# A change to a kernel

A Trainium2 kernel in Tile for eight cores. Each change is traced through the code before it is run; then its result is given, and at the end why.

## The inputs

From the reference program:

~~~python
kernel_name = 'mk_vit_tower_d1_tok_img768_r4_cad461'
~~~

The reference program's inputs, by name, type and shape, before any split over the cores:

~~~text
x: bfloat16 [64, 3, 96, 96]
L0_tok_ln1_g: bfloat16 [768]
L0_tok_ln1_b: bfloat16 [768]
L0_tok_W_lin: bfloat16 [768, 192]
L0_tok_b_lin: bfloat16 [192]
L0_tok_ln2_g: bfloat16 [192]
L0_tok_ln2_b: bfloat16 [192]
L0_tok_pos_embedding: bfloat16 [1, 37, 192]
L0_tok_cls_token: bfloat16 [1, 1, 192]
L0_attn_Wq: bfloat16 [192, 512]
L0_attn_Wk: bfloat16 [192, 512]
L0_attn_Wv: bfloat16 [192, 768]
L0_attn_Wrk: bfloat16 [32, 512]
L0_attn_r_w_bias: bfloat16 [8, 64]
L0_attn_r_r_bias: bfloat16 [8, 64]
L0_attn_Wo: bfloat16 [768, 192]
L0_attn_bo: bfloat16 [192]
L0_ffn_Wg: bfloat16 [192, 8]
L0_ffn_W1: bfloat16 [8, 192, 768]
L0_ffn_b1: bfloat16 [8, 768]
L0_ffn_W2: bfloat16 [8, 768, 192]
L0_ffn_b2: bfloat16 [8, 192]
~~~

## The kernel

This version passes the check below. Parts that the changes do not touch are left out, as marked.

~~~python
import numpy as np
import concourse.bass as bass
from concourse import mybir
f32 = mybir.dt.float32
bf16 = mybir.dt.bfloat16
u32 = mybir.dt.uint32
i32 = mybir.dt.int32
f16 = mybir.dt.float16
Act = mybir.ActivationFunctionType
Alu = mybir.AluOpType
AX = mybir.AxisListType
NB, T, D = 8, 37, 192
NT = NB * T
GRP = [(0, 3), (3, 3), (6, 2)]
CAP = int(1.25 * 64 * T * 2 / 8)
NREL = 2 * T - 1
ND = 1
NS = 8 - ND
def input_shard_spec():
    return {"x": (("core_a", "core_b", "hbm"), None, None, None)}
def _consts():
    import ml_dtypes
# ... lines 23 to 48 left out
def kernel(tc, ins, outs):
# ... lines 50 to 55 left out
    RP = 8 * NREL
    rd = nc.dram_tensor("rel_scratch", [4, 128, RP], bf16)
    hd = nc.dram_tensor("h2_scratch", [NT, D], f32)
    nc.scalar.preload_act_table_set("natural_log_exp_and_others")
    from contextlib import ExitStack
    with ExitStack() as es:
        cp = es.enter_context(tc.sbuf_pool(name="cp", bufs=1))
        wk = es.enter_context(tc.sbuf_pool(name="wk", bufs=2))
        sm = es.enter_context(tc.sbuf_pool(name="sm", bufs=3))
# ... lines 65 to 70 left out
        def pmid(shape, dt, name):
            return pm_.tile(shape, dt, name=name)
        def persist(shape, dt, name):
            return cp.tile(shape, dt, name=name)
        def mmt(shape, name, dt=f32):
            return pp.tile(shape, dt, name=name, tag="mm", bufs=7)
        XN = [pa.tile([48, 1536], bf16, name=f"xn{c}") for c in range(3)]
        XW = [pa.tile([48, 6, 256], bf16, name=f"xw{c}") for c in range(3)]
        Wf = pa.tile([128, 2, 3, D], bf16, name="wlin")
# ... lines 80 to 82 left out
        ROWS = persist([42, D], bf16, "rows")
# ... lines 84 to 94 left out
        def xload(c, eng):
            base = x[0:1]
            eng.dma_start(out=XN[c][:], in_=bass.AP(base.tensor, base.offset + c * 9216, [[27648, NB], [1536, 6], [1, 1536]]))
# ... lines 98 to 106 left out
        for i, key in ((38, "L0_tok_ln2_b"), (39, "L0_attn_bo"), (40, "L0_tok_ln2_g"), (41, "L0_tok_b_lin")):
            (nc.scalar if i % 2 else nc.sync).dma_start(out=ROWS[i:i + 1], in_=ins[key][:].unsqueeze(0))
        nc.sync.dma_start(out=Wrk[:], in_=ins["L0_attn_Wrk"][:, :])
        nc.sync.dma_start(out=Wq[:], in_=ins["L0_attn_Wq"][:].rearrange("(k p) n -> p k n", p=96))
# ... lines 111 to 116 left out
        for e in range(4):
            nc.sync.dma_start(out=W1[0:96, 2 * e:2 * e + 2].rearrange("p e k n -> p (e k) n"), in_=ins["L0_ffn_W1"][2 * e:2 * e + 2].rearrange("e (k p) n -> p (e k) n", p=96))
        nc.sync.dma_start(out=W1[96:97, :, 0], in_=ins["L0_ffn_b1"][:, :].unsqueeze(0))
        identb = cb[:, 0:128]
        sel = [cb[0:42, 128 + 111 * i:128 + 111 * (i + 1)] for i in range(4)]
        peb = cb[0:32, 128 + 444:128 + 444 + NREL]
# ... lines 123 to 125 left out
        nc.vector.memset(wz[:], 0.0)
        epst = persist([128, 1], f32, "epst")
        nc.vector.memset(epst[:], 1e-5)
        XT = pa.tile([128, 6, NB, T], bf16, name="xtok")
        X2 = pa.tile([128, 6, NB, T], bf16, name="xsq")
        hnT = [pmid([96, 2, nb, 64], bf16, f"hnT{g}") for g, (b0, nb) in enumerate(GRP)]
        Q2 = [pmid([128, 4, nb, 64], bf16, f"q2{g}") for g, (b0, nb) in enumerate(GRP)]
        KZ = [pmid([128, 4, nb, 2, T], bf16, f"kz{g}") for g, (b0, nb) in enumerate(GRP)]
        rkZ = pmid([128, 4, 2, NREL], bf16, "rkz")
        RK = [pmid([128, 8, T], bf16, f"rk{j}") for j in range(4)]
        PP = [pmid([128, 8, 64], bf16, f"pp{j}") for j in range(4)]
        PL = persist([128, 3, 9], f32, "pl")
        xT = persist([97, 2, NT], bf16, "xT")
        GW = pa.tile([128, 6, D + 1], bf16, name="gw")
        nc.vector.memset(XT[:, :, :, 0:1], 0.0)
        nc.vector.memset(X2[:, :, :, 0:1], 0.0)
        pwarm = pp.tile([128, 512], f32, name="warm", tag="warm", bufs=1)
# ... lines 143 to 151 left out
        for c in range(3):
            nc.vector.tensor_scalar(out=GW[:, 2 * c, 0:D], in0=Wf[:, 0, c], scalar1=Glf[:, 0, c:c + 1], scalar2=None, op0=Alu.mult)
            nc.scalar.activation(GW[:, 2 * c + 1, 0:D], Wf[:, 1, c], Act.Copy, scale=Glf[:, 1, c:c + 1])
        for c in range(3):
            pt = mmt([128, 12, 48], "ps_xt", bf16)
            xw = XW[c][:].rearrange("p w (a q) -> p w a q", q=16)
            xs = XN[c][:].rearrange("p (a w q) -> p w a q", w=6, q=16)
            nc.vector.tensor_copy(xw[:, 0:4], xs[:, 0:4])
            nc.scalar.copy(xw[:, 4:6], xs[:, 4:6])
            for hh in range(2):
                for w in range(6):
                    nc.tensor.transpose(pt[:, hh * 6 + w, :], XW[c][:, w, hh * 128:hh * 128 + 128], identb[:48, :48])
            for hh in range(2):
                dst = XT[:, 2 * c + hh, :, 1:T].rearrange("p b (h w) -> p b h w", w=6)
                src = pt[:, hh * 6:hh * 6 + 6, :].rearrange("p w (b h) -> p b h w", h=6)
                if hh == 0:
                    nc.vector.tensor_copy(dst, src)
                else:
                    nc.scalar.copy(dst, src)
            nc.vector.tensor_tensor(out=X2[:, 2 * c:2 * c + 2], in0=XT[:, 2 * c:2 * c + 2], in1=XT[:, 2 * c:2 * c + 2], op=Alu.mult)
        pid = nc.gpsimd.partition_id()
        nc.gpsimd.dma_start(out=delta[:], in_=dl_d[bass.ds(pid, 1), :].broadcast_to([128, 8]))
        for g in range(3):
            nc.gpsimd.memset(KZ[g][0:64, :, :, 1, :], 0.0)
            nc.gpsimd.memset(KZ[g][64:128, :, :, 0, :], 0.0)
        identf = persist([128, 128], f32, "identf")
        nc.gpsimd.tensor_copy(identf[:], identb)
        rbf = persist([128, 2, 4], f32, "rbf")
        nc.gpsimd.tensor_copy(rbf[:], rb[:])
# ... lines 181 to 185 left out
            nc.gpsimd.memset(RK[j][32:64], 0.0)
            nc.gpsimd.memset(RK[j][96:128], 0.0)
            nc.gpsimd.memset(PP[j][:, :, T:64], 0.0)
        nc.gpsimd.memset(PL[:], 0.0)
        nc.gpsimd.memset(xT[96:97], 1.0)
        iota = persist([128, NT], f32, "iota")
        nc.gpsimd.iota(iota[:], pattern=[[1, NT]], base=0, channel_multiplier=0, allow_small_or_imprecise_dtypes=True)
        tri = [persist([128, NT], bf16, f"tri{g}") for g in range(3)]
        for g in range(3):
            nc.gpsimd.memset(tri[g][:], 1.0)
            nc.gpsimd.affine_select(out=tri[g][:], in_=tri[g][:], pattern=[[1, NT]], compare_op=Alu.is_gt, fill=0.0, base=-111 * g, channel_multiplier=-1)
        def rstd_of(var_ap, n, tag):
            l = sm.tile([128, 1], f32, name=f"ln_{tag}")
            nc.scalar.activation(l[:n], var_ap, Act.Ln, bias=epst[:n])
            yield
            r = sm.tile([128, 1], f32, name=f"rs_{tag}")
            ei = nc.scalar.activation(r[:n], l[:n], Act.Exp, scale=-0.5)
            if tag == "l4":
                e1s.append(ei)
            return r
        def heat(op, k=1):
            for _ in range(k):
                mm = nc.tensor.matmul(pwarm[:], lhsT=ones[:], rhs=wz[:], start=True, stop=True)
                tc.add_manual_dep(mm.ins, op.ins.name, mybir.DependencyInfo(mybir.DependencyClass.Sync, mybir.DependencyReason.DATA), reason="clock")
        def lnstats(src, n, tag):
            st = sm.tile([128, 6], f32, name=f"bs_{tag}")
            (heat if tag != 'l4' else (lambda o: None))(nc.vector.bn_stats(out=st[:n], in_=src))
            mv = sm.tile([128, 2], f32, name=f"mv_{tag}")
            yield
            nc.vector.bn_aggr(out=mv[:n], in_=st[:n])
            yield
            r = yield from rstd_of(mv[:n, 1:2], n, tag)
            return mv, r
        h = [persist([111, D], f32, f"h{g}") for g in range(3)]
        hb = [persist([111, D], f32, f"hb{g}") for g in range(3)]
        h2 = [persist([111, D], f32, f"h2{g}") for g in range(3)]
        V = [pmid([128, 768], bf16, f"v{j}") for j in range(4)]
        OT = [pmid([96, 8, nb * T], bf16, f"ot{g}") for g, (b0, nb) in enumerate(GRP)]
        RS = [pmid([128, 8, NREL], bf16, f"rs{j}") for j in range(4)]
# ... lines 225 to 227 left out
        PB = persist([111, D], f32, "pb")
        g2 = persist([111, D], f32, "g2")
        bo = persist([111, D], f32, "bo")
        def img(b):
            return (0, b) if b < 3 else (1, b - 3) if b < 6 else (2, b - 6)
        e1s = []
        def after(a, b):
            tc.add_manual_dep(a.ins, b.ins.name, mybir.DependencyInfo(mybir.DependencyClass.NoSync, mybir.DependencyReason.DATA), reason="order")
        def drive(gens):
            gens = list(gens)
            while gens:
                nxt = []
                for gen in gens:
                    try:
                        next(gen)
                        nxt.append(gen)
                    except StopIteration:
                        pass
                gens = nxt
        def delayed(gen, k):
            for _ in range(k):
                yield
            yield from gen
        def tables():
            ps = mmt([128, 4, NREL], "ps_rk")
            for m in range(4):
                nc.tensor.matmul(ps[:, m], lhsT=Wrk[:, m * 128:(m + 1) * 128], rhs=peb, start=True, stop=True)
            for c in range(2):
                nc.scalar.copy(rkZ[c * 64:c * 64 + 64, :, c, :], ps[c * 64:c * 64 + 64])
        def rows_s():
            ps = mmt([111, D], "ps_s")
            for j in range(6):
                nc.tensor.matmul(ps[:], lhsT=ones[:, 0:111], rhs=GW[:, j, 0:D], start=(j == 0), stop=(j == 5))
            nc.scalar.copy(s_bc[:], ps[:])
        def rows_c():
            ps = mmt([111, D], "ps_c")
            nc.tensor.matmul(ps[:], lhsT=sel[3], rhs=ROWS[:], start=True, stop=False)
            for j in range(6):
                nc.tensor.matmul(ps[:], lhsT=Bl[:, j % 2, j // 2:j // 2 + 1].broadcast_to([128, 111]), rhs=Wf[:, j % 2, j // 2], start=False, stop=(j == 5))
            nc.scalar.copy(c_bc[:], ps[:])
        def rows_b():
            for i, dst in enumerate((PB, g2, bo)):
                ps = mmt([111, D], "ps_row")
                nc.tensor.matmul(ps[:], lhsT=sel[i], rhs=ROWS[:], start=True, stop=True)
                nc.scalar.copy(dst[:], ps[:])
        def tok(g):
            b0, nb = GRP[g]
# ... lines 275 to 283 left out
            s1 = sm.tile([128, 1], f32, name="s1")
            nc.vector.tensor_scalar(out=s1[:n], in0=ps[:n, D:D + 1], scalar1=-1.0 / 768, scalar2=None, op0=Alu.mult)
            yield
            mq = sm.tile([128, 1], f32, name="mq1")
            nc.vector.tensor_tensor(out=mq[:n], in0=s1[:n], in1=s1[:n], op=Alu.mult)
            yield
            vr = sm.tile([128, 1], f32, name="vr1")
# ... lines 291 to 294 left out
            nm = sm.tile([128, 1], f32, name="nm1")
            nc.vector.tensor_tensor(out=nm[:n], in0=s1[:n], in1=rs[:n], op=Alu.mult)
            yield
            t1 = wk.tile([111, D], f32, name="t1", bufs=3)
            heat(nc.vector.scalar_tensor_tensor(out=t1[:n], in0=s_bc[:n], scalar=nm[:n], in1=c_bc[:n], op0=Alu.mult, op1=Alu.add))
            yield
            y = wk.tile([111, D], f32, name="y", bufs=3)
# ... lines 302 to 304 left out
            yn = wk.tile([111, D], f32, name="yn")
            heat(nc.vector.scalar_tensor_tensor(out=yn[:n], in0=y[:n], scalar=mv[:n, 0:1], in1=g2[:n], op0=Alu.subtract, op1=Alu.mult))
            yield
            heat(nc.vector.scalar_tensor_tensor(out=h[g][:n], in0=yn[:n], scalar=rs[:n], in1=PB[:n], op0=Alu.mult, op1=Alu.add))
            nc.gpsimd.tensor_tensor(out=hb[g][:n], in0=h[g][:n], in1=bo[:n], op=Alu.add)
            yield
            mv, rs = yield from lnstats(h[g][:n], n, "l3")
            hn = wk.tile([111, D], bf16, name="hn")
            nb_ = sm.tile([128, 1], f32, name="nb_")
            nc.vector.scalar_tensor_tensor(out=nb_[:n], in0=mv[:n, 0:1], scalar=-1.0, in1=rs[:n], op0=Alu.mult, op1=Alu.mult)
            yield
            nc.scalar.activation(hn[:n], h[g][:n], Act.Identity, bias=nb_[:n], scale=rs[:n])
            yield
            pt = mmt([96, 2, 128], "ps_hT", bf16)
            for k in range(2):
                nc.tensor.transpose(pt[:, k, 0:n], hn[:n, k * 96:(k + 1) * 96], identb[:n, :n])
            nc.vector.tensor_copy(hnT[g][:, :, :, 0:T], pt[:, :, 0:n].rearrange("p k (b t) -> p k b t", t=T))
        def q_(g):
            b0, nb = GRP[g]
            n = nb * T
            ps = mmt([128, 4, n], "ps_q")
            for m in range(4):
                for k in range(2):
                    lq = nc.tensor.matmul(ps[:, m], lhsT=Wq[:, k, m * 128:(m + 1) * 128], rhs=hnT[g][:, k, :, 0:T], start=(k == 0), stop=(k == 1))
            nc.vector.scalar_tensor_tensor(out=Q2[g][:, :, :, 0:T].rearrange("p m b t -> p (m b) t"), in0=ps[:].rearrange("p m (b t) -> p (m b) t", t=T), scalar=0.125, in1=rbf[:, 1, :].unsqueeze(2).broadcast_to([128, 4, n]), op0=Alu.mult, op1=Alu.add)
            return lq
        def k_(g):
            b0, nb = GRP[g]
            n = nb * T
            ps = mmt([128, 4, n], "ps_k")
            for m in range(4):
                for k in range(2):
                    nc.tensor.matmul(ps[:, m], lhsT=Wk[:, k, m * 128:(m + 1) * 128], rhs=hnT[g][:, k, :, 0:T], start=(k == 0), stop=(k == 1))
            nc.scalar.copy(KZ[g][0:64, :, :, 0, :].rearrange("p m b t -> p (m b) t"), ps[0:64].rearrange("p m (b t) -> p (m b) t", t=T))
            nc.vector.tensor_copy(KZ[g][64:128, :, :, 1, :].rearrange("p m b t -> p (m b) t"), ps[64:128].rearrange("p m (b t) -> p (m b) t", t=T))
        def v_(j):
            hs2 = wk.tile([96, 2, 2, 64], bf16, name="hs2", bufs=4)
# ... lines 342 to 344 left out
            for u in range(2):
# ... lines 346 to 350 left out
                else:
                    nc.scalar.copy(V[j][:, 384:768], ps[:])
        def rel(j):
            for u in range(2):
# ... lines 355 to 362 left out
                if u == 0:
                    nc.scalar.copy(dst, srcp)
                else:
                    nc.vector.tensor_copy(dst, srcp)
            nc.sync.dma_start(out=rd[j], in_=RS[j][:].rearrange("p h r -> p (h r)"))
        def rel_back(j):
            for i in range(2):
                base = rd[j]
                sk = bass.AP(base.tensor, base.offset + 64 * i * RP + T - 1, [[RP - 1, T], [NREL, 8], [1, T]])
                last = nc.sync.dma_start(out=RK[j][64 * i:64 * i + T], in_=sk)
            return last
# ... lines 374 to 393 left out
            last = rel_back(j)
        for e in range(4):
            dw = nc.sync.dma_start(out=W2[e][:].rearrange("p e k r n -> p (e k) (r n)"), in_=ins["L0_ffn_W2"][2 * e:2 * e + 2].rearrange("e (k p r) n -> p (e k) (r n)", p=128, r=2))
            after(dw, last)
        after(nc.sync.dma_start(out=b2[:], in_=ins["L0_ffn_b2"][:, :]), dw)
        for j in range(4):
            v_(j)
        iota1 = persist([128, 128], f16, "iota1")
        nc.gpsimd.tensor_scalar(out=iota1[:], in0=iota[:, 0:128], scalar1=1.0, scalar2=None, op0=Alu.add)
        xgT = persist([97, 2, NS * 128], bf16, "xgT")
        nc.gpsimd.memset(xgT[96:97], 1.0)
        xb = [persist([111, D], bf16, f"xb{g}") for g in range(3)]
        S_ = [persist([111, NS, 128], bf16, f"S{g}") for g in range(3)]
        NG = [nb * T for b0, nb in GRP]
        TS = [slice(b0 * T, b0 * T + nb * T) for b0, nb in GRP]
        def h2_(g):
            n = NG[g]
            nc.vector.tensor_tensor(out=h2[g][:n], in0=pwo[g][:n], in1=hb[g][:n], op=Alu.add)
            nc.sync.dma_start(out=hd[TS[g], :], in_=h2[g][:n])
        MV, RSD = [], []
        STT = {}
        def bs_(g):
            n = NG[g]
            st = sm.tile([128, 6], f32, name="bs_l4")
            nc.vector.bn_stats(out=st[:n], in_=h2[g][:n])
            STT[g] = st
        def mv_(g):
            n = NG[g]
            mv = sm.tile([128, 2], f32, name="mv_l4")
            nc.vector.bn_aggr(out=mv[:n], in_=STT[g][:n])
            MV.append(mv)
            l = sm.tile([128, 1], f32, name="ln_l4")
            nc.scalar.activation(l[:n], mv[:n, 1:2], Act.Ln, bias=epst[:n])
            r = sm.tile([128, 1], f32, name="rs_l4")
            e1s.append(nc.scalar.activation(r[:n], l[:n], Act.Exp, scale=-0.5))
            RSD.append(r)
        def st_(g):
            bs_(g)
            mv_(g)
        EN = {mybir.EngineType.PE, mybir.EngineType.Activation, mybir.EngineType.DVE, mybir.EngineType.Pool}
        MS = tc.manual_schedule(engines=EN)
        pwo = []
        def wo_(g):
            ps = mmt([111, D], "ps_wo")
            for hh in range(8):
                nc.tensor.matmul(ps[:NG[g]], lhsT=OT[g][:, hh, :], rhs=Wo[:, hh], start=(hh == 0), stop=(hh == 7))
            pwo.append(ps)
        Xf = []
        def xf_(g):
            n = NG[g]
            xf = wk.tile([111, D], f32, name="xf", bufs=3)
            nc.vector.tensor_scalar(out=xf[:n], in0=h2[g][:n], scalar1=MV[g][:n, 0:1], scalar2=RSD[g][:n], op0=Alu.subtract, op1=Alu.mult)
            Xf.append(xf)
        XTF = []
        def xT_(g, pt):
            n = NG[g]
            for k in range(2):
                nc.tensor.transpose(pt[:, k, 0:n], Xf[g][:n, k * 96:(k + 1) * 96], identf[:n, :n])
        def xTf_(g, pt, eng):
            n = NG[g]
            xTf = wk.tile([96, 2, 111], f32, name="xTf", bufs=3)
            eng(xTf[:, :, 0:n], pt[:, :, 0:n])
            nc.gpsimd.tensor_copy(xT[0:96, :, TS[g]], xTf[:, :, 0:n])
            XTF.append(xTf)
        SP_, SD, EX, RI, PTS = [], [], [], [], []
        def S_mm(j):
            S = mmt([128, 8, T], "S")
            for i in range(2):
                r = slice(64 * i, 64 * i + 64)
                g, bi = img(2 * j + i)
                for m in range(4):
                    o = S[r, 2 * m:2 * m + 2, :]
                    nc.tensor.matmul(o, lhsT=Q2[g][:, m, bi, :], rhs=KZ[g][:, m, bi], start=(m == 0), stop=False, skip_group_check=True)
                    nc.tensor.matmul(o, lhsT=dB[:, m:m + 1].broadcast_to([128, 64]), rhs=KZ[g][:, m, bi], start=False, stop=False, skip_group_check=True)
                nc.tensor.matmul(S[r], lhsT=identb[:, r], rhs=RK[j][:], start=False, stop=True, skip_group_check=True)
            SP_.append(S)
        def sd_(j):
            mx = sm.tile([128, 8], f32, name="mx")
            nc.vector.tensor_reduce(out=mx[:], in_=SP_[j][:], axis=AX.X, op=Alu.max)
            sd = wk.tile([128, 8, T], f32, name="sd")
            nc.vector.tensor_tensor(out=sd[:], in0=SP_[j][:], in1=mx[:].unsqueeze(2).broadcast_to([128, 8, T]), op=Alu.subtract)
            ex = wk.tile([128, 8, T], f32, name="ex")
            nc.scalar.activation(ex[:], sd[:], Act.Exp)
            EX.append(ex)
        def su_(j):
            su = sm.tile([128, 8], f32, name="su")
            nc.vector.tensor_reduce(out=su[:], in_=EX[j][:], axis=AX.X, op=Alu.add)
            ri = sm.tile([128, 8], f32, name="ri")
            nc.vector.reciprocal(ri[:], su[:])
            nc.gpsimd.tensor_tensor(out=PP[j][:, :, 0:T], in0=EX[j][:], in1=ri[:].unsqueeze(2).broadcast_to([128, 8, T]), op=Alu.mult)
        def tp_(j):
            pt = mmt([128, 8, 64], "ptp", bf16)
            for i in range(2):
                r = slice(64 * i, 64 * i + 64)
                for hh in range(8):
                    nc.tensor.transpose(pt[r, hh, :], PP[j][r, hh, :], identb[r, r])
            PT = wk.tile([128, 8, T], bf16, name="PT")
            nc.scalar.copy(PT[:], pt[:, :, 0:T])
            PTS.append(PT)
        def pv_(j, e0, e1):
            pos_ = [mmt([96, 8, T], f"po{i}") for i in range(2)]
            for hh in range(8):
                for i in range(2):
                    nc.tensor.matmul(pos_[i][:, hh], lhsT=V[j][64 * i:64 * i + T, hh * 96:(hh + 1) * 96], rhs=PTS[j][64 * i:64 * i + T, hh, :], start=True, stop=True)
            for i in range(2):
                g, bi = img(2 * j + i)
                (e0, e1)[i](OT[g][:, :, bi * T:(bi + 1) * T], pos_[i][:])
        def dum(k):
            for _ in range(k):
                nc.tensor.matmul(pwarm[:], lhsT=ones[:], rhs=wz[:], start=True, stop=True)
        hold = []
        def DV0(o, i):
            hold.append((o, i))
        def DV1():
            for o, i in hold:
                nc.vector.tensor_copy(o, i)
        AC, DV = nc.scalar.copy, nc.vector.tensor_copy
        with tc.manual_schedule(engines=EN):
# ... lines 512 to 534 left out
            pv_(3, AC, DV)
            wo_(0)
            wo_(1)
            h2_(0)
            st_(0)
            pt0 = mmt([96, 2, 128], "ps_xT0")
            pt1 = mmt([96, 2, 128], "ps_xT1")
            wo_(2)
            h2_(1)
            bs_(1)
            xf_(0)
            mv_(1)
            h2_(2)
            bs_(2)
            xT_(0, pt0)
            xTf_(0, pt0, nc.scalar.copy)
            xf_(1)
            mv_(2)
            xT_(1, pt1)
        pp_cm.__exit__(None, None, None)
        pm_cm.__exit__(None, None, None)
        pb = es.enter_context(tc.sbuf_pool(name="pb", bufs=1, reuse_waits="tile"))
        pq = es.enter_context(tc.psum_pool(name="pq", bufs=1, reuse_waits="tile"))
        def pa_t(shape, name, dt=f32):
            return pq.tile(shape, dt, name=name, tag="a", bufs=3)
        def pb_t(shape, name):
            return pq.tile(shape, f32, name=name, tag="b", bufs=1)
        def pc_t(shape, name):
            return pq.tile(shape, f32, name=name, tag="c", bufs=4)
        Hd = [pb.tile([128, 6, NT], bf16, name=f"hd{e}") for e in range(ND)]
        Hs = pb.tile([128, NS * 6, 128], bf16, name="hs")
        OB = [persist([74, 2, D], bf16, f"ob{h}") for h in range(2)]
        OUTR = [pb.tile([74, 8, 2 * D], bf16, name=f"outr{h}") for h in range(2)]
        Y = [pb.tile([128, D], bf16, name=f"y{e}") for e in range(NS)]
        TT = pb.tile([128, NS, NT], bf16, name="tt")
        C = [pb.tile([128, NT], bf16, name=f"C{q}") for q in range(27)]
        Yd = [pb.tile([74, 4, D], f32, name=f"yd{e}") for e in range(ND)]
        h2P = pb.tile([74, 2, 2, D], f32, name="h2p")
        accP = pb.tile([74, 4, D], f32, name="accp")
        Hf = pb.tile([128, 6, NT], bf16, name="hf")
        G = persist([128, 8, 27], f32, "G")
        gt3 = persist([111, 3, 8], f32, "gt3")
        OW = persist([128, NT], f32, "OW")
# ... lines 578 to 584 left out
        wkF = persist([111, 3, 8], f32, "wkF")
        wkN = persist([111, 3, 8], bf16, "wkN")
        ws = persist([128, NS], f32, "ws")
        wkTb = persist([8, NT], bf16, "wkTb")
        wkP = persist([74, 4, 8], f32, "wkP")
        grp8 = [list(range(8))]
        cs6 = [slice((m // 2) * 256 + m % 2, (m // 2) * 256 + 256, 2) for m in range(6)]
        BLK = [slice(148 * (b // 2) + b % 2, 148 * (b // 2) + 148, 2) for b in range(4)]
# ... lines 593 to 595 left out
        def cool(k, w=512):
            for _ in range(k):
                nc.tensor.matmul(warm2[:, 0:w], lhsT=ones[:], rhs=wz[:, 0:w], start=True, stop=True)
        def pg_(g, pg):
            n = NG[g]
            for k in range(2):
                nc.tensor.matmul(pg[:n], lhsT=XTF[g][:, k, 0:n], rhs=WgF[:, k], start=(k == 0), stop=(k == 1))
        M8, I8, TH, O12, Mk, W0, PM = [], [], [], [], [], [], []
        def top_(g, pg):
            n = NG[g]
            m8 = sm.tile([128, 8], f32, name="m8")
            nc.vector.max(out=m8[:n], in_=pg[:n])
            i8 = sm.tile([128, 8], u32, name="i8")
            nc.vector.max_index(out=i8[:n], in_max=m8[:n], in_values=pg[:n])
            df = sm.tile([128, 1], f32, name="df")
            nc.vector.tensor_tensor(out=df[:n], in0=m8[:n, 1:2], in1=m8[:n, 0:1], op=Alu.subtract)
            th = sm.tile([128, 1], f32, name="th")
            nc.scalar.activation(th[:n], df[:n], Act.Tanh, scale=0.5)
            I8.append(i8)
            TH.append(th)
        def hot_(g):
            n = NG[g]
            i8f = sm.tile([128, 2], f32, name="i8f")
            nc.vector.tensor_copy(i8f[:n], I8[g][:n, 0:2])
            o = sm.tile([128, 2, 8], f32, name="o12")
            nc.vector.tensor_tensor(out=o[:n], in0=iota[:n, 0:8].unsqueeze(1).broadcast_to([n, 2, 8]), in1=i8f[:n].unsqueeze(2).broadcast_to([n, 2, 8]), op=Alu.is_equal)
            mk = sm.tile([128, 8], bf16, name="mk")
            nc.vector.tensor_tensor(out=mk[:n], in0=o[:n, 0], in1=o[:n, 1], op=Alu.add)
            O12.append(o)
            Mk.append(mk)
            w0 = sm.tile([128, 1], f32, name="w0")
            nc.gpsimd.tensor_scalar(out=w0[:n], in0=TH[g][:n], scalar1=-0.5, scalar2=0.5, op0=Alu.mult, op1=Alu.add)
            nc.gpsimd.tensor_scalar(out=PL[:n, g, 8:9], in0=w0[:n], scalar1=0.75, scalar2=None, op0=Alu.subtract)
            nc.gpsimd.tensor_tensor(out=PL[:n, g, 0:8], in0=o[:n, 0], in1=o[:n, 1], op=Alu.add)
            W0.append(w0)
        def pos_(g, pos):
            n = NG[g]
            for gg in range(g + 1):
                nc.tensor.matmul(pos[:n, g], lhsT=tri[gg][:NG[gg], TS[g]], rhs=Mk[gg][:NG[gg]], start=(gg == 0), stop=(gg == g))
        def pm_c(g, pos):
            n = NG[g]
            pm = sm.tile([128, 8], f32, name="pm")
            nc.vector.scalar_tensor_tensor(out=pm[:n], in0=pos[:n, g], scalar=1.0, in1=Mk[g][:n], op0=Alu.add, op1=Alu.mult)
            PM.append(pm)
        def S_c(g):
            n = NG[g]
            nc.vector.tensor_tensor(out=S_[g][:n], in0=iota1[:n].unsqueeze(1).broadcast_to([n, NS, 128]), in1=PM[g][:n, ND:8].unsqueeze(2).broadcast_to([n, NS, 128]), op=Alu.is_equal)
        def up_d(e, ms, c0, c1):
            w = c1 - c0
            ph = pc_t([128, len(ms), w], "phd")
            for r, m in enumerate(ms):
                nc.tensor.matmul(ph[:, r], lhsT=W1[:, e, 0, cs6[m]], rhs=xT[:, 0, c0:c1], start=True, stop=False)
                nc.tensor.matmul(ph[:, r], lhsT=W1[0:96, e, 1, cs6[m]], rhs=xT[0:96, 1, c0:c1], start=False, stop=True)
            nc.scalar.activation(Hd[e][:, ms[0]:ms[-1] + 1, c0:c1], ph[:], Act.Gelu)
        def w2(e, m):
            return W2[e // 2][:, e % 2, m // 2, m % 2]
        xTf_(1, pt1, nc.scalar.copy)
        pre = nc.scalar.preload_act_table_set("gelu_and_others")
        pg0 = pa_t([111, 8], "ps_g0")
        pg_(0, pg0)
        xf_(2)
        pt2 = pa_t([96, 2, 128], "ps_xT2")
        pg1 = pa_t([111, 8], "ps_g1")
        pg_(1, pg1)
        xT_(2, pt2)
        top_(0, pg0)
        top_(1, pg1)
        xTf_(2, pt2, nc.vector.tensor_copy)
        hot_(0)
        hot_(1)
        up_d(0, [0, 1], 0, 222)
        pg2 = pa_t([111, 8], "ps_g2")
        pg_(2, pg2)
        for g in range(2):
            nc.gpsimd.tensor_copy(xb[g][:NG[g]], Xf[g][:NG[g]])
        top_(2, pg2)
        hot_(2)
        nc.gpsimd.tensor_copy(xb[2][:NG[2]], Xf[2][:NG[2]])
        up_d(0, [2, 3], 0, 222)
        pos = pb_t([111, 4, 8], "pos")
        pos_(0, pos)
        pos_(1, pos)
        pm_c(0, pos)
        pm_c(1, pos)
        pos_(2, pos)
        for g in range(3):
            nc.tensor.matmul(pos[0:1, 3], lhsT=ones[:NG[g], 0:1], rhs=Mk[g][:NG[g]], start=(g == 0), stop=(g == 2))
        up_d(0, [4, 5], 0, 222)
        for e in range(1, ND):
            for q in range(3):
                up_d(e, [2 * q, 2 * q + 1], 0, 222)
        for e in range(ND):
            up_d(e, list(range(6)), 222, NT)
        S_c(0)
        pm_c(2, pos)
        nc.vector.tensor_reduce(out=fa[:], in_=pos[0:1, 3, ND:8], axis=AX.X, op=Alu.max)
        nc.vector.tensor_scalar(out=fl[:], in0=pos[0:1, 3], scalar1=128.0, scalar2=None, op0=Alu.is_gt)
        nc.vector.tensor_scalar(out=fai[:], in0=fa[:], scalar1=128.0, scalar2=None, op0=Alu.is_gt)
        S_c(1)
        S_c(2)
        with tc.collective(replica_groups=grp8, shared_outs=[G[:]], sems=1) as cc:
            (recv,) = cc.sems
            cc.remote_dma_broadcast_einops(G[:], PL[:].rearrange("p a b -> p (a b)"), remote_sem=recv, repeat="R p f -> S p R f")
            cc.wait_inc(recv, 16, acquire=[G[:]])
        pw = pa_t([128, NT], "pw")
        for g in range(3):
            nc.tensor.transpose(pw[:, TS[g]], PL[:NG[g], g, 8:9].broadcast_to([NG[g], 128]), identf[:NG[g], :NG[g]])
        nc.vector.tensor_copy(OW[:], pw[:])
        Gv = G[:].rearrange("p r (a b) -> p r a b", b=9)
        nc.vector.tensor_tensor(out=Ga[:], in0=Gv[:, :, :, 8], in1=delta[:].unsqueeze(2).broadcast_to([128, 8, 3]), op=Alu.add)
        NA, NP = 3, 7
        def down_d(b):
            py = pa_t([74, D], "pyd")
            for m in range(6):
                nc.tensor.matmul(py[:], lhsT=Hd[0][:, m, BLK[b]], rhs=w2(0, m), start=(m == 0), stop=(m == 5))
            return py
        def sg_(q):
            nc.scalar.activation(C[q][:], OW[:], Act.Sign, scale=-1.0, bias=Ga[:, q // 3, q % 3:q % 3 + 1])
        for b in range(2):
            py = down_d(b)
            nc.scalar.copy(Yd[0][:, b], py[:])
        sg_(0)
        sg_(1)
        def cmp(eng, q):
            eng.tensor_scalar(out=C[q][:], in0=OW[:], scalar1=Ga[:, q // 3, q % 3:q % 3 + 1], scalar2=None, op0=Alu.is_lt)
# ... lines 721 to 725 left out
        for g in range(3):
            n = NG[g]
            w1 = sm.tile([128, 1], f32, name="w1")
            nc.gpsimd.tensor_scalar(out=w1[:n], in0=TH[g][:n], scalar1=0.5, scalar2=0.5, op0=Alu.mult, op1=Alu.add)
            g1 = sm.tile([128, 8], f32, name="g1")
            nc.gpsimd.tensor_scalar(out=g1[:n], in0=O12[g][:n, 0], scalar1=W0[g][:n], scalar2=None, op0=Alu.mult)
            g2_ = sm.tile([128, 8], f32, name="g2_")
            nc.gpsimd.tensor_scalar(out=g2_[:n], in0=O12[g][:n, 1], scalar1=w1[:n], scalar2=None, op0=Alu.mult)
            nc.gpsimd.tensor_tensor(out=gt3[:n, g], in0=g1[:n], in1=g2_[:n], op=Alu.add)
        dq = list(range(NA + NP, 24))
        for q in dq[:6]:
            cmp(nc.vector, q)
        NB2 = NS - 4
        gx = [pc_t([96, 512], f"gx{k}") for k in range(2)]
        gy = [pc_t([96, NB2 * 128], f"gy{k}") for k in range(2)]
        for g in range(3):
            n = NG[g]
            for k in range(2):
                xl = xb[g][:n, k * 96:(k + 1) * 96]
                nc.tensor.matmul(gx[k][:], lhsT=xl, rhs=S_[g][:n, 0:4].rearrange("p e s -> p (e s)"), start=(g == 0), stop=(g == 2))
        for g in range(3):
            n = NG[g]
            for k in range(2):
                xl = xb[g][:n, k * 96:(k + 1) * 96]
                nc.tensor.matmul(gy[k][:], lhsT=xl, rhs=S_[g][:n, 4:NS].rearrange("p e s -> p (e s)"), start=(g == 0), stop=(g == 2))
        pyd = [down_d(2), down_d(3)]
        nc.vector.tensor_copy(xgT[0:96, 0, 0:512], gx[0][:])
        nc.scalar.copy(xgT[0:96, 1, 0:512], gx[1][:])
        nc.vector.tensor_copy(xgT[0:96, 0, 512:NS * 128], gy[0][:])
        nc.scalar.copy(xgT[0:96, 1, 512:NS * 128], gy[1][:])
        for b in range(2):
            nc.scalar.copy(Yd[0][:, 2 + b], pyd[b][:])
        sg_(2)
        def tt_(es_, cp_):
            ne = len(es_)
            pt = pa_t([128, 3, 298], "ptt", bf16)
            for j, i in enumerate(es_):
                for g in range(3):
                    nc.tensor.transpose(pt[:, j, g * 112:g * 112 + NG[g]], S_[g][:NG[g], i, :], identb[:NG[g], :NG[g]])
            a, z = es_[0], es_[-1] + 1
            cp_(TT[:, a:z, 0:222].rearrange("p i (g t) -> p i g t", t=111), pt[:, 0:ne, 0:224].rearrange("p i (g t) -> p i g t", t=112)[:, :, :, 0:111])
            cp_(TT[:, a:z, 222:296], pt[:, 0:ne, 224:298])
        tt_(list(range(0, 3)), nc.vector.tensor_copy)
        tt_(list(range(3, 6)), nc.vector.tensor_copy)
        if NS > 6:
            tt_([6], nc.vector.tensor_copy)
        for q in dq[6:]:
            cmp(nc.vector, q)
        nc.vector.tensor_reduce(out=hsum[:], in_=Mb[:, 0:NA].rearrange("p q e -> p e q"), axis=AX.X, op=Alu.add)
        nc.vector.tensor_copy(hsb[:], hsum[:])
        for g in range(3):
            c1 = wk.tile([128, NT], f32, name="c1")
            nc.vector.scalar_tensor_tensor(out=c1[:], in0=OW[:], scalar=PL[:, g, 8:9], in1=tri[g][:], op0=Alu.is_equal, op1=Alu.mult)
            nc.vector.scalar_tensor_tensor(out=C[24 + g][:], in0=OW[:], scalar=PL[:, g, 8:9], in1=c1[:], op0=Alu.is_lt, op1=Alu.add)
        chunks = [(i, m) for i in range(NS) for m in range(6)]
        pr = pb_t([128, 3, 8], "pr")
        order = [0, 1, 2] + list(range(10, 16)) + [3, 4, 5, 16, 17, 18, 19, 20, 6, 7, 21, 22, 23, 8, 9, 27, 24, 25, 26]
        def pr_(i0, i1):
            for i in range(i0, i1):
                q = order[i]
                for g in range(3):
                    w = 128 if g < 2 else NG[2]
                    t0 = GRP[g][0] * T
                    nc.tensor.matmul(pr[:w, g], lhsT=ones[:, 0:w] if q == 27 else C[q][:, t0:t0 + w], rhs=hsb[:] if q == 27 else Mb[:, q], start=(i == 0 and g == 0), stop=(i == 27), skip_group_check=True)
        def down_mm(i, f=pa_t):
            py = f([128, D], "py")
            for m in range(6):
                nc.tensor.matmul(py[:], lhsT=Hs[:, i * 6 + m, :], rhs=w2(ND + i, m), start=(m == 0), stop=(m == 5))
            return py
        for c0 in range(0, len(chunks), 4):
# ... lines 796 to 799 left out
            cc_ = chunks[c0:c0 + 4]
            ph = pc_t([128, 4, 128], "ph")
            for j, (i, m) in enumerate(cc_):
                e = ND + i
                ss = slice(i * 128, i * 128 + 128)
                nc.tensor.matmul(ph[:, j], lhsT=W1[:, e, 0, cs6[m]], rhs=xgT[:, 0, ss], start=True, stop=False)
                nc.tensor.matmul(ph[:, j], lhsT=W1[0:96, e, 1, cs6[m]], rhs=xgT[0:96, 1, ss], start=False, stop=True)
            nc.scalar.activation(Hs[:, c0:c0 + len(cc_), :], ph[:, 0:len(cc_)], Act.Gelu)
        pys = [down_mm(0)]
        pr_(19, 28)
        pys.append(down_mm(1))
        for n, a in ((111, slice(0, 2)), (74, slice(2, 3))):
            nc.vector.scalar_tensor_tensor(out=wkF[:n, a], in0=pr[:n, a], scalar=float(CAP), in1=gt3[:n, a], op0=Alu.is_lt, op1=Alu.mult)
        for n, a in ((111, slice(0, 2)), (74, slice(2, 3))):
            nc.vector.tensor_copy(wkN[:n, a], wkF[:n, a])
        def down_ev(i, py):
            if i % 2:
                nc.vector.tensor_scalar(out=Y[i][:], in0=py[:], scalar1=ws[:, i:i + 1], scalar2=None, op0=Alu.mult)
            else:
                nc.scalar.activation(Y[i][:], py[:], Act.Copy, scale=ws[:, i:i + 1])
        pws = pb_t([128, NS], "pws")
        for i in range(NS):
            for g in range(3):
                nc.tensor.matmul(pws[:, i:i + 1], lhsT=S_[g][:NG[g], i, :], rhs=wkN[:NG[g], g, ND + i:ND + i + 1], start=(g == 0), stop=(g == 2))
        nc.vector.tensor_copy(ws[:], pws[:])
        pys.append(down_mm(2))
        down_ev(0, pys[0])
        down_ev(1, pys[1])
        down_ev(2, pys[2])
        py3 = down_mm(3, pc_t)
        pk = pb_t([8, NT], "pkt")
        for g in range(3):
            nc.tensor.matmul(pk[:, TS[g]], lhsT=wkN[:NG[g], g], rhs=identb[:NG[g], :NG[g]], start=True, stop=True)
        nc.scalar.copy(wkTb[:], pk[:])
        down_ev(3, py3)
        py4 = down_mm(4, pc_t)
        down_ev(4, py4)
        pk2 = pb_t([74, 4, 8], "pkp")
        for b in range(4):
            nc.tensor.matmul(pk2[:, b], lhsT=wkTb[:, BLK[b]], rhs=identb[:8, :8], start=True, stop=True)
        nc.vector.tensor_copy(wkP[:], pk2[:])
        def acc_(b):
            nc.vector.scalar_tensor_tensor(out=accP[:, b], in0=Yd[0][:, b], scalar=wkP[:, b, 0:1], in1=h2P[:, b // 2, b % 2], op0=Alu.mult, op1=Alu.add)
            for e in range(1, ND):
                nc.vector.scalar_tensor_tensor(out=accP[:, b], in0=Yd[e][:, b], scalar=wkP[:, b, e:e + 1], in1=accP[:, b], op0=Alu.mult, op1=Alu.add)
        acc_(0)
        acc_(1)
        for i in range(5, NS):
            py = down_mm(i)
            down_ev(i, py)
        acc_(2)
        acc_(3)
        po = [pc_t([74, 2, D], f"po{h}") for h in range(2)]
        for h in range(2):
            for x in range(2):
                nc.tensor.matmul(po[h][:, x], lhsT=wkTb[:, BLK[2 * h + x]], rhs=b2[:], start=(x == 0), stop=False, skip_group_check=True)
        for h in range(2):
            for i in range(NS):
                for x in range(2):
                    nc.tensor.matmul(po[h][:, x], lhsT=TT[:, i, BLK[2 * h + x]], rhs=Y[i][:], start=False, stop=(i == NS - 1), skip_group_check=True)
        ENG = [mybir.EngineType.PE, mybir.EngineType.Activation, mybir.EngineType.Pool]
        fv = nc.values_load(fai[0:1, 0:1], engines=ENG, min_val=0, max_val=1)
        with tc.If(fv > 0):
            pt8 = pa_t([8, NT], "pt8")
            for g in range(3):
                n = NG[g]
                ov = sm.tile([128, 8], f32, name="ov")
                nc.gpsimd.tensor_scalar(out=ov[:n], in0=PM[g][:n], scalar1=128.0, scalar2=None, op0=Alu.is_gt)
                nc.gpsimd.tensor_tensor(out=ov[:n], in0=ov[:n], in1=wkF[:n, g], op=Alu.mult)
                nc.tensor.transpose(pt8[:, TS[g]], ov[:n], identf[:n, :n])
            oT = sm.tile([8, NT], f32, name="oT", bufs=1)
            nc.scalar.copy(oT[:], pt8[:])
            pq4 = pa_t([74, 4, 8], "pq4")
            for b in range(4):
                nc.tensor.transpose(pq4[:, b], oT[:, BLK[b]], identf[:8, :8])
            oP = sm.tile([74, 4, 8], f32, name="oP", bufs=1)
            nc.scalar.copy(oP[:], pq4[:])
            for e in range(ND, 8):
                ev = nc.values_load(fl[0:1, e:e + 1], engines=ENG, min_val=0, max_val=1)
                with tc.If(ev > 0):
                    for m in range(6):
                        pf = pa_t([128, NT], "pf")
                        nc.tensor.matmul(pf[:], lhsT=W1[:, e, 0, cs6[m]], rhs=xT[:, 0, :], start=True, stop=False)
                        nc.tensor.matmul(pf[:], lhsT=W1[0:96, e, 1, cs6[m]], rhs=xT[0:96, 1, :], start=False, stop=True)
                        nc.scalar.activation(Hf[:, m, :], pf[:], Act.Gelu)
                    for b in range(4):
                        py = pa_t([74, D], "pyf")
                        for m in range(6):
                            nc.tensor.matmul(py[:], lhsT=Hf[:, m, BLK[b]], rhs=w2(e, m), start=(m == 0), stop=(m == 5))
                        yf = wk.tile([74, D], f32, name="yf")
                        nc.scalar.activation(yf[:], py[:], Act.Copy, scale=oP[:, b, e:e + 1])
                        nc.gpsimd.tensor_tensor(out=accP[:, b], in0=accP[:, b], in1=yf[:], op=Alu.add)
        of = out[:].rearrange("(r b) t d -> r (b t) d", r=8)
        for h in range(2):
            nc.vector.tensor_tensor(out=OB[h][:], in0=po[h][:], in1=accP[:, 2 * h:2 * h + 2], op=Alu.add)
        with tc.collective(replica_groups=grp8, shared_outs=[OUTR[0][:], OUTR[1][:]], sems=2) as cc:
            for h in range(2):
# ... lines 897 to 903 left out
~~~

## The check

Each version is built for the chip and then run in the instruction-level simulator with its race detector on. The run must end, and the outputs must be finite and agree with the reference within bounds. A version can fail by a data race, a semaphore race, a deadlock, NaN or inf, wrong values, a read of memory that it has not written, or a refusal by the build. The simulator fills memory that was never written with NaN and refuses most reads of bytes that still belong to an earlier tile. Tile gives a tile its slot at its first write; tiles of one tag take their slots in the order in which the code first writes them, while other ready work may be reordered; a deadlock over slots is found when the kernel is built. The race detector takes semaphore waits and drains, with what follows from them, as order. Queue order serves between TensorE's matmuls and transposes, except in the row-tile case below; on another engine it does not order a compute instruction's write after an earlier compute instruction's read, whatever the distance. It also counts as data races, when nothing orders them, two engines on one PSUM bank and 32-partition quadrant, reads included; two matmuls from different row tiles of one tiling mode into one bank and quadrant; and two Pool instructions in which different Q7 cores both read or both write the same 16 partitions, the cores being counted from each operand's start partition. A wait on an engine's compute instruction covers its earlier compute instructions. Most reads of SBUF or PSUM bytes last written under another tensor's name are refused, padding included.

## Change 1, to the kernel above

~~~diff
--- before.py
+++ after.py
@@ -195,13 +195,9 @@
             nc.gpsimd.memset(tri[g][:], 1.0)
             nc.gpsimd.affine_select(out=tri[g][:], in_=tri[g][:], pattern=[[1, NT]], compare_op=Alu.is_gt, fill=0.0, base=-111 * g, channel_multiplier=-1)
         def rstd_of(var_ap, n, tag):
-            l = sm.tile([128, 1], f32, name=f"ln_{tag}")
-            nc.scalar.activation(l[:n], var_ap, Act.Ln, bias=epst[:n])
             yield
             r = sm.tile([128, 1], f32, name=f"rs_{tag}")
-            ei = nc.scalar.activation(r[:n], l[:n], Act.Exp, scale=-0.5)
-            if tag == "l4":
-                e1s.append(ei)
+            nc.gpsimd.tensor_scalar(out=r[:n], in0=var_ap, scalar1=1e-5, scalar2=-0.5, op0=Alu.add, op1=Alu.pow)
             return r
         def heat(op, k=1):
             for _ in range(k):
@@ -422,10 +418,8 @@
             mv = sm.tile([128, 2], f32, name="mv_l4")
             nc.vector.bn_aggr(out=mv[:n], in_=STT[g][:n])
             MV.append(mv)
-            l = sm.tile([128, 1], f32, name="ln_l4")
-            nc.scalar.activation(l[:n], mv[:n, 1:2], Act.Ln, bias=epst[:n])
             r = sm.tile([128, 1], f32, name="rs_l4")
-            e1s.append(nc.scalar.activation(r[:n], l[:n], Act.Exp, scale=-0.5))
+            nc.gpsimd.tensor_scalar(out=r[:n], in0=mv[:n, 1:2], scalar1=1e-5, scalar2=-0.5, op0=Alu.add, op1=Alu.pow)
             RSD.append(r)
         def st_(g):
             bs_(g)
@@ -544,12 +538,12 @@
             bs_(1)
             xf_(0)
             mv_(1)
+            xf_(1)
             h2_(2)
             bs_(2)
+            mv_(2)
             xT_(0, pt0)
             xTf_(0, pt0, nc.scalar.copy)
-            xf_(1)
-            mv_(2)
             xT_(1, pt1)
         pp_cm.__exit__(None, None, None)
         pm_cm.__exit__(None, None, None)
~~~

### Trace

1. The diff, in order.
 - `rstd_of`: drops tile `ln_{tag}`, the Ln, the Exp and the `e1s.append`. It keeps one `yield`, and writes `rs_{tag}` by a Pool `tensor_scalar` (add 1e-5, then pow -0.5).
 - `mv_`: makes the same exchange for `ln_l4` and `rs_l4`.
 - Schedule tail: `xf_(1)` moves ahead of `h2_(2)`, and `mv_(2)` moves ahead of `xT_(0, pt0)`. No shape, bank or explicit semaphore changes.

2. Arithmetic. The old pair gave exp(-0.5·ln(v + 1e-5)), since `epst` holds 1e-5 and entered as a bias. The new line gives (v + 1e-5)^-0.5, the same function. For v = 0 both give about 316. Could v + 1e-5 be negative? `bn_aggr` supplies a variance for l3 and l4, and the `vr1` computation is partly left out. A negative sum would already have broken Ln. The result is f32, without the table error of Ln and Exp, so top-2 routing should move no more than before.

3. Operands on Pool. Pool cannot touch PSUM. In `mv_` the input `mv[:n, 1:2]` comes from `sm`, an SBUF pool. In `lnstats`, `mv` is also from `sm`. In `tok`, `vr = sm.tile([128, 1], f32, name="vr1")` is SBUF; the call taking it is left out. The output `r` is SBUF f32, start partition 0, n = 111 or 74. Two immediates on a Pool `tensor_scalar` already occur in `hot_` (mult, add). Is `Alu.pow` legal on Pool? The Trainium skill does not say; this stays a residual risk and no printed line contradicts it.

4. Generator shape. `rstd_of` still contains `yield`, so `yield from rstd_of(...)` remains valid and returns `r`. The number of yields is still one, so `drive` interleaves in the same rounds.

5. `e1s`. It is now an empty list. Would some line index it? In the printed lines only the two removed appends used it, and `pre = nc.scalar.preload_act_table_set(...)` is followed by no reference to it. Left-out lines cannot be judged here. `epst` is still written and may have no reader, which leaves no unwritten read.

6. Cross-engine order. `bn_aggr` on DVE writes `mv`, Pool reads it, DVE reads `r` in `xf_` as scalar2, and `tok` reads `rs` on DVE and on ScalarE as `scale=rs[:n]`. Every access goes through a tile, so Tile generates the waits. What rested on the removed waits? DVE formerly waited for ScalarE's Exp and now waits for Pool's pow; the consumers name `r` itself. `r` is written in full over [:n] before being read over [:n].

7. Slots. `rs_l4` has three tiles in three buffers (`sm`, bufs=3), as have `mv_l4` and `bs_l4`; no reuse occurs at all. `xf` has bufs=3 for g = 0, 1, 2. The lists `MV` and `RSD` are still appended in the order 0, 1, 2. Space only shrinks, by the `ln_` tags.

8. Manual order on DVE in the tail:
 - h2_(0), bn 0, aggr 0, h2_(1), bn 1, xf_(0), aggr 1, xf_(1), h2_(2), bn 2, aggr 2.
 - Pool: pow 0, pow 1, pow 2, then the copy inside xTf_(0).
 - PE: wo 0, wo 1, wo 2, transposes of xf 0, transposes of xf 1.
 - ScalarE: the xTf_(0) copy.
 Can this cycle? xf_(1) waits for pow 1, which waits for aggr 1, just before it on DVE. pow 2 waits for aggr 2, which needs wo 2; wo 2 needs `OT[2]` from pv_(3), already issued, not anything later. The Pool copy behind pow 2 is only delayed. xT_(0) and xT_(1) need Xf 0 and 1, both issued. No backward edge appears.

9. PSUM slots. Tag `mm` has 7 buffers. First writes by PE remain po, po, wo 0, wo 1, wo 2, pt0, pt1: seven tiles. The reordering moved no PE instruction, so slot sequence is unchanged. DVE's xf_(1) touches only SBUF, so no new bank neighbour arises.

10. `Xf` and `XTF` indices. `Xf[1]` is appended before `xT_(1, pt1)`; `xf_(2)` later finds `MV[2]` and `RSD[2]`. In `tok`, Pool also runs `hb[g]`, which follows the l2 pow that feeds h[g]; its program order agrees with the data order. Its earlier Pool memsets and iota do not depend on `tok`.

11. Pool against Pool. Each pow starts at partition 0 for input and output, so core k reads and writes its own 16 partitions; neighbours such as the `xTf` copies start at 0 too. The pow input comes from DVE, so no Pool-to-Pool stale read arises.

12. Weighing. No race, cycle or unwritten byte was found. The riskiest new access is the Pool read of `mv[:n, 1:2]`, closed by `mv = sm.tile([128, 2], f32, name="mv_l4")` being a tracked SBUF tile. What remains is the build's view of pow on Pool and unseen users of `e1s`. The forecast is a pass.

Verdict before the run: it passes the check (chance of passing: 80 in 100).

### Result

The version was refused by the build.

~~~text
AssertionError: tensor_scalar on nc.gpsimd: op0=add and op1=pow must each be one of bypass, add, subtract, mult, max, min, is_equal, is_gt, is_ge, is_le, is_lt, the Pool engine's TENSOR_SCALAR op set (neuron-cc: NCC_IXCG966 "Instruction engine check failed (Pool)"; a bit-vector op pair is a Vector-engine-only form there, NCC_IBIR766). not_equal and the bit-vector ops run on nc.vector.tensor_scalar; divide, pow, mod and abs_max on neither engine's tensor_scalar
~~~

## Why change 1 failed

Another version passed the same check. Against the failing version (the hunks that bear on the fault; 8 others are left out):

~~~diff
--- before.py
+++ after.py
@@ -195,9 +195,13 @@
             nc.gpsimd.memset(tri[g][:], 1.0)
             nc.gpsimd.affine_select(out=tri[g][:], in_=tri[g][:], pattern=[[1, NT]], compare_op=Alu.is_gt, fill=0.0, base=-111 * g, channel_multiplier=-1)
         def rstd_of(var_ap, n, tag):
+            l = sm.tile([128, 1], f32, name=f"ln_{tag}")
+            nc.scalar.activation(l[:n], var_ap, Act.Ln, bias=epst[:n])
             yield
             r = sm.tile([128, 1], f32, name=f"rs_{tag}")
-            nc.gpsimd.tensor_scalar(out=r[:n], in0=var_ap, scalar1=1e-5, scalar2=-0.5, op0=Alu.add, op1=Alu.pow)
+            ei = nc.scalar.activation(r[:n], l[:n], Act.Exp, scale=-0.5)
+            if tag == "l4":
+                e1s.append(ei)
             return r
         def heat(op, k=1):
             for _ in range(k):
@@ -418,8 +424,10 @@
             mv = sm.tile([128, 2], f32, name="mv_l4")
             nc.vector.bn_aggr(out=mv[:n], in_=STT[g][:n])
             MV.append(mv)
+            l = sm.tile([128, 1], f32, name="ln_l4")
+            nc.scalar.activation(l[:n], mv[:n, 1:2], Act.Ln, bias=epst[:n])
             r = sm.tile([128, 1], f32, name="rs_l4")
-            nc.gpsimd.tensor_scalar(out=r[:n], in0=mv[:n, 1:2], scalar1=1e-5, scalar2=-0.5, op0=Alu.add, op1=Alu.pow)
+            e1s.append(nc.scalar.activation(r[:n], l[:n], Act.Exp, scale=-0.5))
             RSD.append(r)
         def st_(g):
             bs_(g)
~~~

The change computes the reciprocal standard deviation on Pool in two places: `nc.gpsimd.tensor_scalar(out=r[:n], in0=var_ap, scalar1=1e-5, scalar2=-0.5, op0=Alu.add, op1=Alu.pow)` in `rstd_of`, and the same form on `mv[:n, 1:2]` in `mv_`.

The message states the rule: each op of a Pool `tensor_scalar` must be one of bypass, add, subtract, mult, max, min and the comparisons is_equal, is_gt, is_ge, is_le, is_lt. `Alu.add` is in the set and `Alu.pow` is not, so the builder's assertion stops the build. The message adds that `pow` is on neither engine's `tensor_scalar`, so the vector engine would not take it either. Either line would be refused alone; `rstd_of` is likely the one met first, since the token generators use it, but the message does not name the line. The rule comes from the message.

The repair brings back `Act.Ln` with `bias=epst[:n]` and `Act.Exp` with `scale=-0.5` on ScalarE in both places. That removes the forbidden op, so it is a cure and silences nothing. The hunks shown do not touch the reordering of `xf_(1)` and `mv_(2)`, which the message does not concern.

On a chip. The build refuses this version, so no program exists and nothing reaches a chip.

The trace in hindsight. Step 3 reached the deciding place and let it go. It asked "Is `Alu.pow` legal on Pool?", answered that the skill does not say, and closed with "no printed line contradicts it", so the absence of a rule served as permission. Its supporting case, the two immediates in `hot_`, uses mult and add, which shows the operand form and nothing about `pow`.

Before the run, the printed code gave a warning and no proof: the Pool `tensor_scalar` calls shown use mult, add, subtract and `is_gt`, the general `cmp(eng, q)` uses `is_lt`, and `pow` appears nowhere in the printed kernel, which takes this root by Ln and Exp on ScalarE. The op set itself is not printed. Step 12 kept the doubt, but named the `mv` read as the riskiest access and left 80 for a pass.

Step 9 lists seven `mm` tiles and calls their order unchanged; its list puts wo 2 before pt0 and pt1, which agrees with the PE order. The order and slot steps bear on no reported fault.

To carry over. When a change moves arithmetic to a Pool `tensor_scalar`, check each of op0 and op1 against that engine's op set; `pow` is outside it and, by the message, outside the vector engine's `tensor_scalar` too.
